# A change to a kernel

A Trainium2 kernel in raw Bass. Each change is traced through the code before it is run; then its result is given, and at the end why.

## The inputs

The reference program's inputs, by name, type and shape:

~~~text
L0_attn_src: float32 [4, 1024, 128]
L0_attn_ln1_g: float32 [128]
L0_attn_ln1_b: float32 [128]
L0_attn_ln2_g: float32 [128]
L0_attn_ln2_b: float32 [128]
L0_attn_W1: float32 [128, 512]
L0_attn_b1: float32 [512]
L0_attn_W2: float32 [512, 128]
L0_attn_b2: float32 [128]
L0_ffn_gate_w: float32 [8, 128]
L0_ffn_w1: float32 [8, 512, 128]
L0_ffn_b1: float32 [8, 512]
L0_ffn_w2: float32 [8, 128, 512]
L0_ffn_b2: float32 [8, 128]
L0_ffn_sw1: float32 [512, 128]
L0_ffn_sb1: float32 [512]
L0_ffn_sw2: float32 [128, 512]
L0_ffn_sb2: float32 [128]
L0_c: float32 [4, 128]
L0_wmod: float32 [128, 768]
~~~

## The kernel

This version passes the check below. Parts that the changes do not touch are left out, as marked.

~~~python
from contextlib import ExitStack
import concourse.bass as bass
from concourse import mybir
F32 = mybir.dt.float32
F16 = mybir.dt.float16
U8 = mybir.dt.uint8
BF16 = mybir.dt.bfloat16
I32 = mybir.dt.int32
ALU = mybir.AluOpType
ACT = mybir.ActivationFunctionType
AX = mybir.AxisListType
P = 128
D = 128
F = 512
B = 4
S = 1024
NT = 32
NU = 8
NX = 9
EPS = 1e-5
BIG = -1e9
TOKS = 256
CAP = NT * P + TOKS
ROW = D + 2
NTL = 2 * NT * P // TOKS + 7
SHARED = NX - 1
NSC = 16
NSTG = 2
NR, NY, NG, NM = 6, 4, 3, 14
NW = (NTL + 7) // 8
FIRST, ALIAS, COUNTS, EXPERTS = -22, 67, 83, 86
LATE = {3: dict(h2_T=57, gate=58, route_a=59, route_x=59, route_b=60, route_p=61, route_c=62, dispatch=62),
# ... lines 33 to 40 left out
SHARED_AT = [67, 68, 71, 73, 74, 75, 76, 77, 78, 79, 80, 81, 82, 83, 84, 85]
def steps(at, period=8, count=NU, late=None, later=0):
    out = {}
    for u in range(count):
        k = LATE[u][late] + later if late in LATE.get(u, ()) else at + period * u
        out.setdefault(k, []).append(u)
    return out
KEYS, VALUES, MAX_A, MAX_B, MAX_C = (steps(k, 4, 16) for k in (-8, -5, -2, -2, -1))
PAIRS = steps(-1, 2, NT)
AHEAD = 6
STATIC = {-20: 0, -15: 1, -11: 2}
LN1_A, LN1_N, LN1_B, LN1_C, LN1_D, RESIDUAL = (steps(k) for k in (-22, -19, -18, -16, -15, 9))
LN2_A, LN2_N, LN2_B = steps(12, late="ln2_a"), steps(13, late="ln2_n"), steps(14, late="ln2_b")
X1_T, X1_LO = steps(15, late="x1_T"), steps(16, late="x1_lo")
FF_1, FF_1B = steps(17, late="ff_1"), steps(19, late="ff_1b")
FF_R, FF_RB = steps(18, late="ff_r"), steps(20, late="ff_rb")
FF_2 = steps(21, late="ff_2")
LN3_A, LN3_N, LN3_B = steps(23, late="ln3_a"), steps(25, late="ln3_n"), steps(26, late="ln3_b")
LN4_A, LN4_N, LN4_B = steps(27, late="ln4_a"), steps(29, late="ln4_n"), steps(30, late="ln4_b")
PAYLOAD, H2_T = steps(32, late="payload"), steps(34, late="h2_T")
GATE, ROUTE_A, ROUTE_X = steps(35, late="gate"), steps(36, late="route_a"), steps(37, late="route_x")
ROUTE_B, ROUTE_P, ROUTE_C = steps(38, late="route_b"), steps(39, late="route_p"), steps(40, late="route_c")
DISPATCH = [steps(41 + t, late="dispatch", later=t) for t in range(4)]
ATT_A, ATT_B = steps(3, 2, NT), steps(4, 2, NT)
LOAD, SPLIT = steps(-8, 2, 2 + 2 * NX), steps(-6, 2, 2 + 2 * NX)
MODULATE, GATES = steps(-14, 1, B - 1), steps(3, 16, B)
NSH = 2 * NU
NQ = NSH + NTL
TILE = {SHARED_AT[q] if q < NSH else EXPERTS + q - NSH: q for q in range(NQ + 3)}
LAST = max(TILE)
def adaln_block_kernel(nc, src, c_t, wmod, ln1_g, ln1_b, ln2_g, ln2_b, aw1, ab1, aw2, ab2,
                       gate_t, w1_t, b1_t, w2_t, b2_r, out):
    ctx = ExitStack()
    with ctx:
        def sb(name, shape, dt=F32, stack=ctx):
            return stack.enter_context(nc.sbuf_tensor(name, shape, dt))
        def sem(name):
            return ctx.enter_context(nc.semaphore(name))
        V, A, T, G, Y = nc.vector, nc.scalar, nc.tensor, nc.gpsimd, nc.sync
        X = sb("X", [P, NT, D])
        H = sb("H", [P, NT, D])
        MOD = sb("MOD", [P, B, 7, D])
# ... lines 83 to 98 left out
        nidx = sb("nidx", [2, 1])
        stg = sb("stg", [P, NSTG, F])
        ident = sb("ident", [P, P])
        id16 = sb("id16", [P, P], F16)
        own = sb("own", [64, 64], F16)
        far = sb("far", [64, P], F16)
        edge = sb("edge", [P, 2, P], BF16)
# ... lines 106 to 110 left out
        PAY = sb("PAY", [P, 2, 4, 2, ROW], I32)
        RT = sb("RT", [P, 2, 4, 5, 8])
        OO = sb("OO", [P, 2, 2, 4, 8])
        MB = sb("MB", [P, 2, 4, 8], BF16)
        gs = sb("gs", [P, 2, 4, 4])
        gs8 = sb("gs8", [P, 2, 8])
        SLF = sb("SLF", [P, 2, 2, 4])
        SL = sb("SL", [P, 2, 2, 4], I32)
        CAR = sb("CAR", [P, 8])
        CARB = sb("CARB", [P, 8], BF16)
        TOK = sb("TOK", [P, NT, 2], I32)
        codes = sb("codes", [P, 8])
        eoff = sb("eoff", [P, 8])
        lower = sb("lower", [P, P], BF16)
        onesb = sb("onesb", [P, P], BF16)
# ... lines 126 to 130 left out
        ps = [ctx.enter_context(nc.psum_tensor(f"ps{i}", [P, 512], F32)) for i in range(8)]
        SM, ST, VO = ps[0:2], ps[2:4], ps[4]
        MISC = [*ps[5:8], VO, *SM, *ST]
# ... lines 134 to 143 left out
        att = ExitStack()
        PT = sb("PT", [P, 2, 2, F], F32, att)
        OS = sb("OS", [P, 2, 2, 2, 64], F32, att)
# ... lines 147 to 151 left out
        VW = sb("VW", [P, 2, 2, 2, D], F32, att)
        VP = sb("VP", [P, 2, 2, 8, 48], F32, att)
        hTh = sb("hTh", [P, 2, F], F16, att)
        hTl = sb("hTl", [P, 2, F], F16, att)
        QB = sb("QB", [P, 3, 8, 4, 2, 64], F16, att)
        KS = sb("KS", [P, 3, 2, 8, 256], F16, att)
# ... lines 158 to 162 left out
        tri = sb("tri", [1, 8, 8])
# ... lines 164 to 170 left out
        EID = sb("EID", [1, NW], I32)
# ... lines 172 to 174 left out
        RWI = sb("RWI", [1, 8 * NW], I32)
# ... lines 176 to 178 left out
        PADR = sb("PADR", [P, 2, ROW], I32)
        XM = sb("XM", [P, NTL, 2, 2], I32)
# ... lines 181 to 185 left out
        YB = sb("YB", [P, NT, D])
        keys_d = nc.dram_tensor("scr_keys", (3, 8, 2, 8, B * S), F16, kind="Internal").ap()
        queries_d = nc.dram_tensor("scr_queries", (16, 3, 8, 2, 8, 256), F16, kind="Internal").ap()
        values_d = nc.dram_tensor("scr_values", (B * S, D), F32, kind="Internal").ap()
        rows_d = nc.dram_tensor("scr_rows", (8 * CAP + TOKS, ROW), I32, kind="Internal").ap()
        back_d = nc.dram_tensor("scr_back", (2 * NT * P, D), F32, kind="Internal").ap()
        d_x = [sem(f"d_x{u}") for u in range(NU)]
        d_ct, d_wm, d_rows, d_small = sem("d_ct"), sem("d_wm"), sem("d_rows"), sem("d_small")
        d_stg = [sem(f"d_stg{i}") for i in range(NSTG)]
        d_hT = sem("d_hT")
        d_kept = sem("d_kept")
        d_keys = [sem(f"d_keys{i}") for i in range(3)]
        d_values = [sem(f"d_values{i}") for i in range(2)]
        d_max = sem("d_max")
        d_sent = [sem(f"d_sent{i}") for i in range(2)]
        d_pads, d_out = sem("d_pads"), sem("d_out")
        d_xt = [sem(f"d_xt{i}") for i in range(NR)]
        d_xm = [sem(f"d_xm{i}") for i in range(NM)]
        d_y = [sem(f"d_y{i}") for i in range(NY)]
        d_back = [sem(f"d_back{u}") for u in range(NU)]
        c_made = sem("c_made")
        MADE = {name: n + 1 for n, name in enumerate(
            "half id nidx own far onesb edge vp id16 ones lower tok codes gt iota tri padr".split())}
        m_full = [sem(f"m_full{i}") for i in range(8)]
        m_free = [sem(f"m_free{i}") for i in range(8)]
        s_sm, s_st, s_vo = sem("s_sm"), sem("s_st"), sem("s_vo")
        a_sig, a_b2, a_hi, a_split, a_exp, a_vp, a_os, a_pay, a_ex, a_far = (
            sem(f"a_{n}") for n in "sig b2 hi split exp vp os pay ex far".split())
        a_norm = [sem(f"a_norm{i}") for i in range(4)]
        s_dve = sem("s_dve")
        v_sig, v_silu, v_edge, v_b2, v_own, v_mod, v_gate, v_max, v_nm, v_rest, v_res = (
            sem(f"v_{n}") for n in "sig silu edge b2 own mod gate max nm rest res".split())
        v_lm, v_mb, v_slots, v_car, v_pad, v_eid, v_rwi, v_xT, v_g, v_y, v_out, v_x2 = (
            sem(f"v_{n}") for n in "lm mb slots car pad eid rwi xT g y out x2".split())
        v_seed = [sem(f"v_seed{i}") for i in range(4)]
        v_scaled = [sem(f"v_scaled{i}") for i in range(4)]
        v_shifted = [sem(f"v_shifted{i}") for i in range(4)]
        s_pool = sem("s_pool")
        p_split, p_xb, p_att, p_rest, p_tok = (
            sem(f"p_{n}") for n in "split xb att rest tok".split())
        p_rstd = [sem(f"p_rstd{i}") for i in range(4)]
        p_shifted = [sem(f"p_shifted{i}") for i in range(4)]
        def sent_back(u, c):
            first = NT * P * c + F * u
            return back_d[first:first + F, :].rearrange("(p t) d -> p t d", t=4)
        def bc(v):
            return v.unsqueeze(1).broadcast_to([P, 4, D])
        def unit(t, u):
            return t[:, 4 * u:4 * u + 4, :]
# ... lines 235 to 239 left out
        def staged(n):
            s = stg[:, n % NSTG, :]
            return s.rearrange("p (j d) -> p j d", d=D) if len(pieces[n][1].shape) == 3 else s
        bank_of = {}
        def bank(*use):
            return MISC[bank_of[use][0]]
        def full(*use):
            i, before = bank_of[use]
            return m_full[i], before + 1
        def freed(*use):
            i, before = bank_of[use]
            return m_free[i], before + 1
        def frees(*use):
            return m_free[bank_of[use][0]]
        def first_half(n):
            return n % 4 == 0
        def last_half(n):
            return n % 4 == 3
        def stored(n):
            return n // 2 + (2 if n % 2 and not last_half(n) else 1)
        def values_landed(n):
            return 16 * sum(3 if first_half(i) or last_half(i) else 2 for i in range(n % 2, n + 1, 2))
        def norm_on_scalar(u):
            return u < NU - 2
# ... lines 264 to 267 left out
        def turned(u):
            return unit(H, u).rearrange("p t d -> p (t d)").bitcast(F16).rearrange("p (h n) -> p h n", h=2)
        LAG = dict(first=0, rest=1, second=2, send=3)
        def tile_of(step, part):
            q = TILE.get(step, -1) - LAG[part]
            return q if 0 <= q < NQ else None
        def tensor_program():
            ring = [0, 1, 2]
            used = [0] * 8
            def hold(i, use):
                bank_of[use] = i, used[i]
                if used[i]:
                    T.wait_ge(m_free[i], used[i])
                used[i] += 1
                return MISC[i]
            def take(*use):
                ring.append(ring.pop(0))
                return hold(ring[-1], use)
            def fill(ins, *use):
                ins.then_inc(m_full[bank_of[use][0]], 1)
            def window(k):
                n, c = k // 4, k % 4
                return lambda rows, g: KS[0:rows, n % 3, c % 2, g, P * (c // 2):P * (c // 2) + P]
            def queries(k):
                n, c = k // 4, k % 4
                return lambda rows, g: QB[0:rows, n % 3, g, c].rearrange("p h q -> p (h q)")
            def beyond(k):
                return {0: 0, 15: 1}.get(k % 16)
            def scores(k):
# ... lines 297 to 300 left out
                for hf in range(2):
                    if k:
                        T.wait_ge(a_exp, 2 * (k - 1) + hf + 1)
                    if v is not None:
                        T.matmul(ST[hf][:].rearrange("p (g x) -> p g x", x=P), edge[:, v],
# ... lines 306 to 311 left out
            def weigh(k):
                T.wait_ge(a_exp, 2 * k + 2)
                T.wait_ge(a_vp, k // 2 + 1)
                if k:
                    T.wait_ge(a_os, k)
                for r in range(2):
                    for hh in range(2):
# ... lines 319 to 324 left out
            def smax(k):
                n, c = k // 4, k % 4
                keys, query, v = window(k), queries(k), beyond(k)
                if k == 0:
                    T.wait_ge(c_made, MADE["edge"])
                if c == 0:
                    if n < 3:
                        T.wait_ge(v_own, n + 1)
                        T.wait_ge(a_far, n + 1)
                    T.wait_ge(d_keys[n % 3], 96 * (n // 3 + 1))
                for hf in range(2):
                    if k:
                        T.wait_ge(v_max, 2 * (k - 1) + hf + 1)
                    if v is not None:
                        T.matmul(SM[hf][:].rearrange("p (g x) -> p g x", x=P), onesb[:],
# ... lines 340 to 345 left out
            def transposed(name, u, view):
                bk = take(name, u)
                for j in range(4):
                    t = T.transpose(bk[:, 128 * j:128 * j + 128], view[:, j, :], ident[:])
                fill(t, name, u)
            def layer1(name, u, j, w1, xhi, xlo):
                bk = take(name, u, j)
                cs = slice(128 * j, 128 * j + 128)
                T.matmul(bk[:], w1[0][:, cs], xhi, start=True, stop=False)
                T.matmul(bk[:], w1[0][:, cs], xlo, start=False, stop=False)
                fill(T.matmul(bk[:], w1[1][:, cs], xhi, start=False, stop=True), name, u, j)
            def layer2(name, u, rh, rl, w2, brow):
                bk = take(name, u)
                for t in range(4):
                    o = bk[:, 128 * t:128 * t + 128]
                    for j in range(4):
                        lh = rh[:, j, 128 * t:128 * t + 128]
                        ll = rl[:, j, 128 * t:128 * t + 128]
                        T.matmul(o, lh, w2[0][:, j, :], start=(j == 0), stop=False)
                        T.matmul(o, lh, w2[1][:, j, :], start=False, stop=False)
                        T.matmul(o, ll, w2[0][:, j, :], start=False, stop=False)
                    t = T.matmul(o, ones2[:], b2s[:, brow, :], start=False, stop=True)
                fill(t, name, u)
            def modulate(b):
                for hlf in range(2):
                    bk = take("mod", b, hlf)
                    if b == 0 and hlf == 0:
                        T.wait_ge(v_silu, 1)
                        T.wait_ge(d_wm, 16)
                    fill(T.matmul(bk[:, 0:384], sBc[:, b, :], wm[:, 384 * hlf:384 * hlf + 384], start=True, stop=True),
                         "mod", b, hlf)
            words = {}
            columns = {}
            def first_layer(q, xhi, xlo, weights):
                for half in range(2):
                    bk = hold(4 + 2 * (q % 2) + half, ("first", q, half))
                    for jj in range(2):
                        o = bk[:, TOKS * jj:TOKS * jj + TOKS]
                        wh, wl = weights(2 * half + jj)
                        T.matmul(o, wh, xhi, start=True, stop=False)
                        T.matmul(o, wh, xlo, start=False, stop=False)
                        t = T.matmul(o, wl, xhi, start=False, stop=True)
                    fill(t, "first", q, half)
# ... lines 389 to 401 left out
            def shared_first(q):
                u, cs = q // 2, slice(TOKS * (q % 2), TOKS * (q % 2) + TOKS)
                if q == 0:
                    T.wait_ge(p_split, len(pieces))
                T.wait_ge(*freed("h2T", u))
                first_layer(q, turned(u)[:, 0, cs], turned(u)[:, 1, cs],
                            lambda j: (w1h[:, SHARED, P * j:P * j + P], w1l[:, SHARED, P * j:P * j + P]))
            def shared_second(q):
                second_layer(q, lambda j: (w2c[:, SHARED, j, 0], w2c[:, SHARED, j, 1]), b2s[:, SHARED, :])
            def expert_first(q):
                i = q - NSH
                if i == 0:
                    T.wait_ge(v_eid, 1)
                if i % 8 == 0:
                    words[i // 8] = T.value_load(EID[0:1, i // 8:i // 8 + 1], min_val=0, max_val=2 ** 24 - 1)
                e = columns[i] = T.snap(((words[i // 8] >> 3 * (i % 8)) & 7) * 2 * F)
                T.wait_ge(d_xt[i % NR], 16 * (i // NR + 1))
                first_layer(q, xT[:, i % NR, 0, :], xT[:, i % NR, 1, :],
                            lambda j: [w[:, 256 * j:][:, bass.ds(e, 256)].bitcast(F16) for w in wflat1])
            def expert_second(q):
                e = T.snap(columns.pop(q - NSH) * 2)
                second_layer(q, lambda j: [w2f[:, 4 * D * j + 2 * D * hl:][:, bass.ds(e, 2 * D)].bitcast(F16)
                                           for hl in range(2)], b2f[:, bass.ds(e >> 3, 2 * D)].bitcast(F16))
# ... lines 425 to 524 left out
        def scalar_program():
            def high(name, u, hi):
                A.wait_ge(*full(name, u))
                A.activation(hi, bank(name, u)[:], ACT.Copy).then_inc(a_hi, 1)
                hi_count[name, u] = len(hi_count) + 1
            def normalise(ln, slot, u, o, view):
                A.wait_ge(p_rstd[ln], u + 1)
                for i in range(4):
                    z = A.activation(o[:, i, :], view[:, i, :], ACT.Identity, scale=vn[:, slot, i, 1:2],
                                     bias=nmean[:, slot, i:i + 1])
                z.then_inc(a_norm[ln], 1)
            def hidden1(name, u, j, rh, r, func, bias):
                A.wait_ge(*full(name, u, j))
                A.activation(r[:, j % 2, :], bank(name, u, j)[:], func, bias=bias[:, j:j + 1])
                A.activation(rh[:, j, :], bank(name, u, j)[:], func, bias=bias[:, j:j + 1]).then_inc(frees(name, u, j), 1)
            def ff_act(u, j):
                if u and j == 0:
                    A.wait_ge(*full("ff2", u - 1))
                if 4 * u + j >= 2:
                    w = 4 * u + j - 2
                    wu, wj = w // 4, w % 4
                    if wu < 6 and wj % 2:
                        A.wait_ge(p_rest, 2 * wu + wj // 2 + 1)
                    else:
                        A.wait_ge(v_rest, 2 * wu + wj // 2 + 1 if wu < 6 else 12 + 4 * (wu - 6) + wj + 1)
                hidden1("ff1", u, j, rh0, r32, ACT.Relu, ab1c)
            words = {}
            def gelus(q):
# ... lines 553 to 559 left out
                for half in range(2):
                    if q >= NG:
                        A.wait_ge(v_g, 2 * (q - NG) + half + 1)
                    A.wait_ge(*full("first", q, half))
                    for jj in range(2):
                        j = 2 * half + jj
                        bias = b1f[:, j:][:, bass.ds(e, 1)] if i >= 0 else b1c[:, SHARED, j:j + 1]
                        z = A.activation(g32[:, q % NG, TOKS * j:TOKS * j + TOKS],
                                         bank("first", q, half)[:, TOKS * jj:TOKS * jj + TOKS], ACT.Gelu, bias=bias)
                    z.then_inc(frees("first", q, half), 1)
            A.dma_start(ct[:], c_t).then_inc(d_ct, 16)
            for k in range(FIRST, LAST + 1):
                if k == ALIAS:
                    A.wait_ge(p_att, NT)
                if 0 <= k < 64:
                    for hf in range(2):
                        A.wait_ge(s_st, 2 * k + hf + 1)
                        A.activation(PT[:, k % 2, hf, :], ST[hf][:], ACT.Exp).then_inc(a_exp, 1)
                if 1 <= k <= 64:
                    n = k - 1
                    if n % 2 == 0 and n >= 4:
                        A.wait_ge(*full("att", n // 2 - 2))
                    A.wait_ge(s_vo, n + 1)
                    A.activation(OS[:, (n // 2) % 2, :, n % 2, :],
                                 VO[:, 0:P].rearrange("p (r q) -> p r q", r=2), ACT.Copy).then_inc(a_os, 1)
                for n in SPLIT.get(k, ()):
                    A.wait_ge(d_stg[n % NSTG], 16 * (n // NSTG + 1))
                    A.activation(pieces[n][1], staged(n), ACT.Copy).then_inc(a_split, 1)
                if k == -21:
                    A.wait_ge(d_ct, 16)
                    A.activation(sE[:], ct[:], ACT.Exp, scale=-1.0).then_inc(a_sig, 1)
                if k == -14:
                    A.wait_ge(d_small, 112)
                    A.activation(b2hi[:], b2row[:], ACT.Copy).then_inc(a_b2, 1)
                for m in PAIRS.get(k, ()):
                    n = m // 2
                    if m == 0:
                        A.wait_ge(c_made, MADE["vp"])
                    A.wait_ge(d_values[n % 2], values_landed(n))
                    if m >= 2:
                        A.wait_ge(s_vo, 2 * m - 2)
                    for w in range(2):
                        z = A.activation(VP[:, m % 2, w].rearrange("p i (a x) -> p i a x", a=3)[:, :, 0:3:2, 0:8],
                                         VW[:, n % 2, w, m % 2].rearrange("p (a i x) -> p i a x", a=2, x=8), ACT.Copy)
                    z.then_inc(a_vp, 1)
                if k in STATIC:
                    i = STATIC[k]
                    if i == 0:
                        A.wait_ge(c_made, MADE["far"])
                    A.activation(KS[0:64, i].rearrange("p a g (w x) -> p (a g w) x", x=P),
                                 far[:].unsqueeze(1).broadcast_to([64, 32, P]), ACT.Copy).then_inc(a_far, 1)
                for u in LN1_C.get(k, ()):
                    if u >= 2:
                        A.wait_ge(d_hT, 144 * (u - 1))
                    high("hT", u, hTh[:, u % 2, :])
                for u in X1_T.get(k, ()):
                    if u:
                        A.wait_ge(*full("ff1", u - 1, 3))
                    high("x1T", u, xh[:])
                for u in FF_1.get(k, ()):
# ... lines 620 to 624 left out
                for u in H2_T.get(k, ()):
                    A.wait_ge(*full("h2T", u))
                    A.activation(turned(u).rearrange("p h n -> p (h n)"), bank("h2T", u)[:].bitcast(F16),
                                 ACT.Copy).then_inc(frees("h2T", u), 1)
                for u in LN1_N.get(k, ()):
                    normalise(0, u, u, unit(H, u), unit(X, u))
# ... lines 631 to 659 left out
        def vector_program():
            count = 0
            def did(ins):
                nonlocal count
                count += 1
                ins.then_inc(s_dve, 1)
                return count
            def stats(ln, slot, view):
                for i in range(4):
                    z = V.bn_stats(st6[:, slot, i, :], view[:, i, :])
                V.wait_ge(s_dve, did(z))
                for i in range(4):
                    z = V.bn_aggr(mv[:, slot, i, :], st6[:, slot, i, :])
                V.wait_ge(s_dve, did(z))
                V.tensor_scalar(vn[:, slot, :, 0], mv[:, slot, :, 1], EPS, None, ALU.add).then_inc(v_seed[ln], 1)
            def normalise(ln, slot, u, o, view):
                V.wait_ge(p_rstd[ln], u + 1)
                for i in range(4):
                    z = V.tensor_scalar(o[:, i, :], view[:, i, :], vn[:, slot, i, 1:2], nmean[:, slot, i:i + 1],
                                        ALU.mult, ALU.add)
                normed[ln, u] = did(z)
            def scaled(ln, u, view, scale):
                if (ln, u) in normed:
                    V.wait_ge(s_dve, normed[ln, u])
                else:
                    V.wait_ge(a_norm[ln], u + 1)
                return V.tensor_tensor(view, view, scale, ALU.mult)
            def low(name, u, hi, lo):
                V.wait_ge(a_hi, hi_count[name, u])
                V.tensor_tensor(lo, bank(name, u)[:], hi, ALU.subtract).then_inc(frees(name, u), 1)
            def rest(u, j):
                V.wait_ge(*freed("ff1", u, j))
                V.tensor_tensor(rl0[:, j, :], r32[:, j % 2, :], rh0[:, j, :], ALU.subtract).then_inc(v_rest, 1)
            def tile_rest(q):
                if q >= NG:
                    V.wait_ge(*full("second", q - NG))
                for half in range(2):
                    cs = slice(2 * TOKS * half, 2 * TOKS * half + 2 * TOKS)
                    V.wait_ge(*freed("first", q, half))
                    V.wait_ge(s_dve, did(V.tensor_copy(gh[:, q % NG, cs], g32[:, q % NG, cs])))
                    V.tensor_tensor(gl[:, q % NG, cs], g32[:, q % NG, cs], gh[:, q % NG, cs],
                                    ALU.subtract).then_inc(v_g, 1)
# ... lines 702 to 722 left out
            for k in range(FIRST, LAST + 1):
# ... lines 724 to 876 left out
                for b in ([0] if k == -20 else [n + 1 for n in MODULATE.get(k, ())]):
                    for hlf in range(2):
                        V.wait_ge(*full("mod", b, hlf))
                        V.tensor_copy(MOD[:, b, 3 * hlf:3 * hlf + 3, :],
                                      bank("mod", b, hlf)[:, 0:384].rearrange("p (a d) -> p a d", d=D)).then_inc(
                            frees("mod", b, hlf), 1)
                    V.wait_ge(*freed("mod", b, 0))
                    V.wait_ge(*freed("mod", b, 1))
                    V.tensor_scalar(MOD[:, b, CA1, :], MOD[:, b, CA1, :], 1.0, None, ALU.add)
                    mod_done[b] = did(V.tensor_scalar(MOD[:, b, CB1, :], MOD[:, b, CB1, :], 1.0, None, ALU.add))
# ... lines 887 to 897 left out
                if k == -21:
                    V.wait_ge(a_sig, 1)
                    V.wait_ge(s_dve, did(V.tensor_scalar(sE[:], sE[:], 1.0, None, ALU.add)))
                    V.wait_ge(s_dve, did(V.reciprocal(sE[:], sE[:])))
                    V.wait_ge(s_dve, did(V.tensor_tensor(sT[:], ct[:], sE[:], ALU.mult)))
                    V.tensor_copy(sBc[:], sT[:].unsqueeze(2).broadcast_to([P, 4, P])).then_inc(v_silu, 1)
                if k == -14:
                    V.wait_ge(a_b2, 1)
                    V.wait_ge(c_made, MADE["nidx"])
                    V.wait_ge(s_dve, did(V.memset(b2s[:], 0.0)))
                    V.scalar_tensor_tensor(b2s[0:2], b2hi[:], nidx[:], b2row[:], ALU.mult, ALU.add).then_inc(v_b2, 1)
                    V.wait_ge(v_b2, 1)
                    V.memset(VW[0:32, 0, 0, 0], 0.0)
                    V.memset(VW[96:P, 1, 1, 1], 0.0).then_inc(v_edge, 1)
                if k in STATIC:
                    i = STATIC[k]
                    V.memset(KS[64:P, i], 1.0)
                    V.memset(QB[64:P, i], 0.0)
                    if i == 0:
                        V.wait_ge(c_made, MADE["own"])
                    V.tensor_copy(QB[0:64, i].rearrange("p g c h q -> p (g c h) q"),
                                  own[:].unsqueeze(1).broadcast_to([64, 64, 64])).then_inc(v_own, 1)
                if k == 4:
                    V.memset(CAR[:], 0.0)
                    V.memset(CARB[:], 0.0).then_inc(v_car, 1)
                for u in LN2_N.get(k, ()):
                    if not norm_on_scalar(u):
                        normalise(1, 8 + u, u, unit(H, u), unit(H, u))
# ... lines 926 to 940 left out
                q = tile_of(k, "rest")
# ... lines 942 to 952 left out
        def gpsimd_program():
            count = 0
            def did(ins):
                nonlocal count
                count += 1
                ins.then_inc(s_pool, 1)
                return count
            def select(tile, cond, fill, base_, pattern, cm):
                return G.affine_select(out=tile, in_=tile, compare_op=cond, fill=fill, base=base_, pattern=pattern,
                                       channel_multiplier=cm)
            def zeros_then(t, value=0.0):
                G.wait_ge(s_pool, did(G.memset(t, value)))
            def diag(t, base_=0):
                return select(t, ALU.not_equal, 1.0, base_, [[-1, t.shape[-1]]], 1)
            def rstd(ln, slot, u):
                y = vn[:, slot, :, 1]
                G.wait_ge(v_seed[ln], u + 1)
                minus = did(G.tensor_scalar(nmean[:, slot], mv[:, slot, :, 0], -1.0, None, ALU.mult))
                G.wait_ge(c_made, MADE["half"])
                z = did(G.tensor_tensor(y, vn[:, slot, :, 0], mhalf[:], ALU.pow))
                G.wait_ge(s_pool, max(minus, z))
                G.tensor_tensor(nmean[:, slot], nmean[:, slot], y, ALU.mult).then_inc(p_rstd[ln], 1)
            def rest(u, j):
                G.wait_ge(*freed("ff1", u, j))
                G.tensor_tensor(rl0[:, j, :], r32[:, j % 2, :], rh0[:, j, :], ALU.subtract).then_inc(p_rest, 1)
            G.memset(mhalf[:], -0.5).then_inc(c_made, 1)
            zeros_then(ident[:])
            diag(ident[:]).then_inc(c_made, 1)
            G.iota(nidx[:], pattern=[[0, 1]], base=0, channel_multiplier=-1,
                   allow_small_or_imprecise_dtypes=True).then_inc(c_made, 1)
            for k in range(FIRST, LAST + 1):
                if k == ALIAS:
                    G.wait_ge(p_att, NT)
                for u in FF_R.get(k, ()):
                    if u < 6:
# ... lines 988 to 993 left out
                for t in ATT_B.get(k, ()):
                    if t % 4 == 0:
                        G.wait_ge(d_kept, 16 * (t // 4 + 1))
                    G.wait_ge(*freed("att", t))
                    G.tensor_tensor(H[:, t, :], H[:, t, :], atile[:, t % 2, :], ALU.add).then_inc(p_att, 1)
                for u in LN1_A.get(k, ()):
                    rstd(0, u, u)
# ... lines 1001 to 1003 left out
                for u in RESIDUAL.get(k, ()):
                    G.wait_ge(v_gate, u // 2 + 1)
                    G.tensor_tensor(unit(X, u), unit(X, u), bc(MOD[:, u // 2, BA, :]), ALU.add).then_inc(p_xb, 1)
                for u in LN2_A.get(k, ()):
                    rstd(1, 8 + u, u)
# ... lines 1009 to 1018 left out
                for t in range(4):
                    for u in DISPATCH[t].get(k, ()):
                        if t == 0:
                            G.wait_ge(v_slots, u + 1)
                            G.wait_ge(a_pay, u + 1)
                            G.wait_ge(p_tok, u + 1)
                        for c in range(2):
                            G.indirect_dma_start(
                                rows_d, bass.IndirectOffsetOnAxis(ap=SL[:, u % 2, c, t:t + 1], axis=0),
                                PAY[:, u % 2, t, c, :], None).then_inc(d_sent[u % 2], 16)
                for n in SPLIT.get(k, ()):
                    G.wait_ge(a_split, n + 1)
                    G.tensor_tensor(pieces[n][2], staged(n), pieces[n][1], ALU.subtract).then_inc(p_split, 1)
                if k == -22:
                    zeros_then(own[:])
                    select(own[:], ALU.not_equal, 32768.0, 0, [[-1, 64]], 1).then_inc(c_made, 1)
                    zeros_then(far[:])
                    G.wait_ge(s_pool, did(select(far[:], ALU.is_ge, -32768.0, 0, [[1, P]], -1)))
                    select(far[:], ALU.is_ge, -32768.0, 64, [[-1, P]], 1).then_inc(c_made, 1)
                if k == -19:
                    G.memset(onesb[:], 1.0).then_inc(c_made, 1)
                    zeros_then(edge[:])
                    G.memset(edge[0:1, 0, 0:32], BIG)
                    G.memset(edge[0:1, 1, 96:P], BIG).then_inc(c_made, 1)
                if k == -14:
                    zeros_then(VP[:])
                    G.memset(VP[:].rearrange("p s w i (a x) -> p (s w i) a x", a=3)[:, :, 0:3:2, 8:9], 1.0).then_inc(c_made, 1)
                if k == -11:
                    zeros_then(id16[:])
                    diag(id16[:]).then_inc(c_made, 1)
                if k == 4:
                    zeros_then(ones2[:])
                    G.memset(ones2[0:2], 1.0).then_inc(c_made, 1)
                    zeros_then(lower[:], 1.0)
                    select(lower[:], ALU.is_gt, 0.0, 0, [[1, P]], -1).then_inc(c_made, 1)
                    G.iota(TOK[:].rearrange("p (u t) c -> p u t c", t=4), pattern=[[F, NU], [1, 4], [NT * P, 2]], base=0,
                           channel_multiplier=4).then_inc(c_made, 1)
# ... lines 1056 to 1059 left out
                    G.wait_ge(d_small, 112)
                    G.wait_ge(s_pool, did(G.tensor_copy(gth[:], gt32[:])))
                    G.tensor_tensor(gtl[:], gt32[:], gth[:], ALU.subtract).then_inc(c_made, 1)
                if k == 69:
# ... lines 1064 to 1069 left out
                    zeros_then(tri[:], 1.0)
                    select(tri[:], ALU.is_ge, 0.0, 0, [[1, 8], [-1, 8]], 0).then_inc(c_made, 1)
                    zeros_then(PADR[:], 0)
                    G.iota(PADR[:, :, D + 1:D + 2], pattern=[[0, 2], [0, 1]], base=2 * NT * P, channel_multiplier=1).then_inc(c_made, 1)
# ... lines 1074 to 1089 left out
        def sync_program():
            def fetch(i):
                if i >= NR:
                    Y.wait_ge(*full("first", NSH + i - NR, 1))
                r = Y.value_load(RWI[0:1, i:i + 1], min_val=0, max_val=8 * CAP)
                Y.dma_start_transpose(xT[:, i % NR], rows_d[bass.ds(r, TOKS), 0:D].bitcast(F16)).then_inc(d_xt[i % NR], 16)
                Y.dma_start(XM[:, i], rows_d[bass.ds(r, TOKS), D:D + 2].rearrange("(c p) w -> p c w", p=P)).then_inc(
                    d_xm[i % NM], 16)
# ... lines 1098 to 1111 left out
            for k in range(FIRST, LAST + 1):
                if k == ALIAS:
                    Y.wait_ge(p_att, NT)
                for n in MAX_C.get(k, ()):
                    Y.wait_ge(*freed("nm", n))
                    Y.dma_start(QB[120:121, n % 3].rearrange("p g c h q -> p (g c) (h q)"), nmT[:]).then_inc(d_max, 16)
                for u in LN1_D.get(k, ()):
                    if u:
                        Y.wait_ge(d_kept, 16 * u)
                        Y.wait_ge(d_hT, 144 * u)
                    Y.wait_ge(p_shifted[0], u + 1)
                    Y.dma_start(values_d[F * u:F * u + F, :].rearrange("(t p) d -> p t d", p=P), unit(H, u)).then_inc(d_kept, 16)
                    Y.wait_ge(*freed("hT", u))
                    for i, part in enumerate((hTl, hTh, hTh)):
                        Y.dma_start(keys_d[i, :, :, :, F * u:F * u + F].rearrange("d h g x -> (h g) d x"),
                                    part[:, u % 2, :]).then_inc(d_hT, 16)
                    for n in (2 * u, 2 * u + 1):
                        for i, part in enumerate((hTh, hTh, hTl)):
                            Y.dma_start(queries_d[n, i].rearrange("d h g x -> (h g) d x"),
                                        part[:, u % 2, 256 * (n % 2):256 * (n % 2) + 256]).then_inc(d_hT, 16)
                for n in KEYS.get(k, ()):
                    if n < 3:
                        Y.wait_ge(v_own, n + 1)
                    else:
                        Y.wait_ge(s_st, 8 * (n - 2))
                    Y.wait_ge(d_hT, 144 * stored(n))
                    for h in range(2):
                        rows_ = slice(64 + 32 * h, 88 + 32 * h)
                        Y.dma_start(QB[rows_, n % 3, :, :, h].rearrange("p g c q -> p (g c) q"),
                                    queries_d[n, :, :, h].rearrange("s d g (c q) -> (s d) (g c) q", q=64)
                                    ).then_inc(d_keys[n % 3], 16)
                        keys = keys_d[:, :, h].rearrange("s d g x -> (s d) g x")
                        for par in range(2):
                            x = 256 * n - 32 + 64 * par
                            lo = 32 if first_half(n) and par == 0 else 0
                            hi = 224 if last_half(n) and par == 1 else 256
                            Y.dma_start(KS[rows_, n % 3, par, :, lo:hi], keys[:, :, x + lo:x + hi]).then_inc(d_keys[n % 3], 16)
                for n in VALUES.get(k, ()):
                    if n < 2:
                        Y.wait_ge(v_edge, 1)
                    else:
                        Y.wait_ge(a_vp, 2 * n - 2)
                    Y.wait_ge(d_kept, 16 * stored(n))
                    for par in range(2):
                        x = 256 * n - 32 + 64 * par
# ... lines 1157 to 1200 left out
_ORDER = ["src", "c_t", "wmod", "ln1_g", "ln1_b", "ln2_g", "ln2_b", "aw1", "ab1", "aw2", "ab2",
          "gate_t", "w1_t", "b1_t", "w2_t", "b2_r"]
def kernel(**inputs):
# ... lines 1204 to 1210 left out
    b2 = np.concatenate([i["L0_ffn_b2"], i["L0_ffn_sb2"][None]])
# ... lines 1212 to 1224 left out
    for name in _ORDER:
        a = np.ascontiguousarray(laid[name])
        arrays[f"in_{name}"] = a
        args.append(nc.dram_tensor(f"in_{name}", a.shape, mybir.dt.from_np(a.dtype), kind="ExternalInput").ap())
    o = nc.dram_tensor("out_0", (4, 1024, 128), mybir.dt.float32, kind="ExternalOutput").ap()
# ... lines 1230 to 1233 left out
~~~

## The check

Each version is built for the chip and then run in the instruction-level simulator with its race detector on. The run must end, and the outputs must be finite and agree with the reference within bounds. A version can fail by a data race, a semaphore race, a deadlock, NaN or inf, wrong values, a read of memory that it has not written, or a refusal by the build. The simulator fills memory that was never written with NaN and refuses most reads of bytes that still belong to an earlier tile.

## Change 1, to the kernel above

~~~diff
--- before.py
+++ after.py
@@ -45,11 +45,14 @@
         k = LATE[u][late] + later if late in LATE.get(u, ()) else at + period * u
         out.setdefault(k, []).append(u)
     return out
-KEYS, VALUES, MAX_A, MAX_B, MAX_C = (steps(k, 4, 16) for k in (-8, -5, -2, -2, -1))
+VALUES, MAX_A, MAX_B, MAX_C = (steps(k, 4, 16) for k in (-5, -2, -2, -1))
+KEYS = {-15: [0], -14: [1], -13: [2], **{4 * n - 8: [n] for n in range(3, 16)}}
 PAIRS = steps(-1, 2, NT)
 AHEAD = 6
-STATIC = {-20: 0, -15: 1, -11: 2}
-LN1_A, LN1_N, LN1_B, LN1_C, LN1_D, RESIDUAL = (steps(k) for k in (-22, -19, -18, -16, -15, 9))
+MASKS, ZEROS = {-20: 0, -17: 1, -16: 2}, {-21: 0, -16: 1, -14: 2}
+LN1_A, LN1_N, LN1_B, LN1_C, LN1_D = (
+    {k + (8 * u if u > 1 else u): [u] for u in range(NU)} for k in (-22, -19, -18, -16, -15))
+RESIDUAL = steps(9)
 LN2_A, LN2_N, LN2_B = steps(12, late="ln2_a"), steps(13, late="ln2_n"), steps(14, late="ln2_b")
 X1_T, X1_LO = steps(15, late="x1_T"), steps(16, late="x1_lo")
 FF_1, FF_1B = steps(17, late="ff_1"), steps(19, late="ff_1b")
@@ -63,7 +66,7 @@
 DISPATCH = [steps(41 + t, late="dispatch", later=t) for t in range(4)]
 ATT_A, ATT_B = steps(3, 2, NT), steps(4, 2, NT)
 LOAD, SPLIT = steps(-8, 2, 2 + 2 * NX), steps(-6, 2, 2 + 2 * NX)
-MODULATE, GATES = steps(-14, 1, B - 1), steps(3, 16, B)
+MODULATE, GATES = steps(-12, 1, B - 1), steps(3, 16, B)
 NSH = 2 * NU
 NQ = NSH + NTL
 TILE = {SHARED_AT[q] if q < NSH else EXPERTS + q - NSH: q for q in range(NQ + 3)}
@@ -193,6 +196,7 @@
         d_ct, d_wm, d_rows, d_small = sem("d_ct"), sem("d_wm"), sem("d_rows"), sem("d_small")
         d_stg = [sem(f"d_stg{i}") for i in range(NSTG)]
         d_hT = sem("d_hT")
+        d_hq = [sem(f"d_hq{i}") for i in range(2)]
         d_kept = sem("d_kept")
         d_keys = [sem(f"d_keys{i}") for i in range(3)]
         d_values = [sem(f"d_values{i}") for i in range(2)]
@@ -205,12 +209,12 @@
         d_back = [sem(f"d_back{u}") for u in range(NU)]
         c_made = sem("c_made")
         MADE = {name: n + 1 for n, name in enumerate(
-            "half id nidx own far onesb edge vp id16 ones lower tok codes gt iota tri padr".split())}
+            "half id own far onesb edge nidx vp id16 ones lower tok codes gt iota tri padr".split())}
         m_full = [sem(f"m_full{i}") for i in range(8)]
         m_free = [sem(f"m_free{i}") for i in range(8)]
         s_sm, s_st, s_vo = sem("s_sm"), sem("s_st"), sem("s_vo")
-        a_sig, a_b2, a_hi, a_split, a_exp, a_vp, a_os, a_pay, a_ex, a_far = (
-            sem(f"a_{n}") for n in "sig b2 hi split exp vp os pay ex far".split())
+        a_sig, a_b2, a_hi, a_split, a_exp, a_vp, a_os, a_pay, a_ex = (
+            sem(f"a_{n}") for n in "sig b2 hi split exp vp os pay ex".split())
         a_norm = [sem(f"a_norm{i}") for i in range(4)]
         s_dve = sem("s_dve")
         v_sig, v_silu, v_edge, v_b2, v_own, v_mod, v_gate, v_max, v_nm, v_rest, v_res = (
@@ -221,8 +225,8 @@
         v_scaled = [sem(f"v_scaled{i}") for i in range(4)]
         v_shifted = [sem(f"v_shifted{i}") for i in range(4)]
         s_pool = sem("s_pool")
-        p_split, p_xb, p_att, p_rest, p_tok = (
-            sem(f"p_{n}") for n in "split xb att rest tok".split())
+        p_split, p_xb, p_att, p_rest, p_tok, p_zero = (
+            sem(f"p_{n}") for n in "split xb att rest tok zero".split())
         p_rstd = [sem(f"p_rstd{i}") for i in range(4)]
         p_shifted = [sem(f"p_shifted{i}") for i in range(4)]
         def sent_back(u, c):
@@ -330,7 +334,6 @@
                 if c == 0:
                     if n < 3:
                         T.wait_ge(v_own, n + 1)
-                        T.wait_ge(a_far, n + 1)
                     T.wait_ge(d_keys[n % 3], 96 * (n // 3 + 1))
                 for hf in range(2):
                     if k:
@@ -588,7 +591,7 @@
                 if k == -21:
                     A.wait_ge(d_ct, 16)
                     A.activation(sE[:], ct[:], ACT.Exp, scale=-1.0).then_inc(a_sig, 1)
-                if k == -14:
+                if k == -9:
                     A.wait_ge(d_small, 112)
                     A.activation(b2hi[:], b2row[:], ACT.Copy).then_inc(a_b2, 1)
                 for m in PAIRS.get(k, ()):
@@ -602,15 +605,11 @@
                         z = A.activation(VP[:, m % 2, w].rearrange("p i (a x) -> p i a x", a=3)[:, :, 0:3:2, 0:8],
                                          VW[:, n % 2, w, m % 2].rearrange("p (a i x) -> p i a x", a=2, x=8), ACT.Copy)
                     z.then_inc(a_vp, 1)
-                if k in STATIC:
-                    i = STATIC[k]
-                    if i == 0:
-                        A.wait_ge(c_made, MADE["far"])
-                    A.activation(KS[0:64, i].rearrange("p a g (w x) -> p (a g w) x", x=P),
-                                 far[:].unsqueeze(1).broadcast_to([64, 32, P]), ACT.Copy).then_inc(a_far, 1)
                 for u in LN1_C.get(k, ()):
                     if u >= 2:
-                        A.wait_ge(d_hT, 144 * (u - 1))
+                        A.wait_ge(d_hT, 48 * (u - 1))
+                        for i in range(2):
+                            A.wait_ge(d_hq[i], 48 * (u - 1))
                     high("hT", u, hTh[:, u % 2, :])
                 for u in X1_T.get(k, ()):
                     if u:
@@ -901,7 +900,7 @@
                     V.wait_ge(s_dve, did(V.reciprocal(sE[:], sE[:])))
                     V.wait_ge(s_dve, did(V.tensor_tensor(sT[:], ct[:], sE[:], ALU.mult)))
                     V.tensor_copy(sBc[:], sT[:].unsqueeze(2).broadcast_to([P, 4, P])).then_inc(v_silu, 1)
-                if k == -14:
+                if k == -9:
                     V.wait_ge(a_b2, 1)
                     V.wait_ge(c_made, MADE["nidx"])
                     V.wait_ge(s_dve, did(V.memset(b2s[:], 0.0)))
@@ -909,14 +908,16 @@
                     V.wait_ge(v_b2, 1)
                     V.memset(VW[0:32, 0, 0, 0], 0.0)
                     V.memset(VW[96:P, 1, 1, 1], 0.0).then_inc(v_edge, 1)
-                if k in STATIC:
-                    i = STATIC[k]
-                    V.memset(KS[64:P, i], 1.0)
-                    V.memset(QB[64:P, i], 0.0)
+                if k in MASKS:
+                    i = MASKS[k]
                     if i == 0:
                         V.wait_ge(c_made, MADE["own"])
+                        V.wait_ge(c_made, MADE["far"])
+                    V.wait_ge(p_zero, i + 1)
                     V.tensor_copy(QB[0:64, i].rearrange("p g c h q -> p (g c h) q"),
-                                  own[:].unsqueeze(1).broadcast_to([64, 64, 64])).then_inc(v_own, 1)
+                                  own[:].unsqueeze(1).broadcast_to([64, 64, 64]))
+                    V.tensor_copy(KS[0:64, i].rearrange("p a g (w x) -> p (a g w) x", x=P),
+                                  far[:].unsqueeze(1).broadcast_to([64, 32, P])).then_inc(v_own, 1)
                 if k == 4:
                     V.memset(CAR[:], 0.0)
                     V.memset(CARB[:], 0.0).then_inc(v_car, 1)
@@ -978,6 +979,15 @@
             G.memset(mhalf[:], -0.5).then_inc(c_made, 1)
             zeros_then(ident[:])
             diag(ident[:]).then_inc(c_made, 1)
+            zeros_then(own[:])
+            select(own[:], ALU.not_equal, 32768.0, 0, [[-1, 64]], 1).then_inc(c_made, 1)
+            zeros_then(far[:])
+            G.wait_ge(s_pool, did(select(far[:], ALU.is_ge, -32768.0, 0, [[1, P]], -1)))
+            select(far[:], ALU.is_ge, -32768.0, 64, [[-1, P]], 1).then_inc(c_made, 1)
+            G.memset(onesb[:], 1.0).then_inc(c_made, 1)
+            zeros_then(edge[:])
+            G.memset(edge[0:1, 0, 0:32], BIG)
+            G.memset(edge[0:1, 1, 96:P], BIG).then_inc(c_made, 1)
             G.iota(nidx[:], pattern=[[0, 1]], base=0, channel_multiplier=-1,
                    allow_small_or_imprecise_dtypes=True).then_inc(c_made, 1)
             for k in range(FIRST, LAST + 1):
@@ -1029,18 +1039,11 @@
                 for n in SPLIT.get(k, ()):
                     G.wait_ge(a_split, n + 1)
                     G.tensor_tensor(pieces[n][2], staged(n), pieces[n][1], ALU.subtract).then_inc(p_split, 1)
-                if k == -22:
-                    zeros_then(own[:])
-                    select(own[:], ALU.not_equal, 32768.0, 0, [[-1, 64]], 1).then_inc(c_made, 1)
-                    zeros_then(far[:])
-                    G.wait_ge(s_pool, did(select(far[:], ALU.is_ge, -32768.0, 0, [[1, P]], -1)))
-                    select(far[:], ALU.is_ge, -32768.0, 64, [[-1, P]], 1).then_inc(c_made, 1)
-                if k == -19:
-                    G.memset(onesb[:], 1.0).then_inc(c_made, 1)
-                    zeros_then(edge[:])
-                    G.memset(edge[0:1, 0, 0:32], BIG)
-                    G.memset(edge[0:1, 1, 96:P], BIG).then_inc(c_made, 1)
-                if k == -14:
+                if k in ZEROS:
+                    i = ZEROS[k]
+                    G.memset(QB[:, i], 0.0)
+                    G.memset(KS[:, i].bitcast(I32), 0x3C003C00).then_inc(p_zero, 1)
+                if k == -12:
                     zeros_then(VP[:])
                     G.memset(VP[:].rearrange("p s w i (a x) -> p (s w i) a x", a=3)[:, :, 0:3:2, 8:9], 1.0).then_inc(c_made, 1)
                 if k == -11:
@@ -1117,24 +1120,28 @@
                     Y.dma_start(QB[120:121, n % 3].rearrange("p g c h q -> p (g c) (h q)"), nmT[:]).then_inc(d_max, 16)
                 for u in LN1_D.get(k, ()):
                     if u:
+                        Y.wait_ge(d_hT, 48 * u)
+                        for i in range(2):
+                            Y.wait_ge(d_hq[i], 48 * u)
                         Y.wait_ge(d_kept, 16 * u)
-                        Y.wait_ge(d_hT, 144 * u)
+                    Y.wait_ge(*freed("hT", u))
+                    hi, lo = hTh[:, u % 2, :], hTl[:, u % 2, :]
+                    for i, part in enumerate((lo, hi, hi)):
+                        Y.dma_start(keys_d[i, :, :, :, F * u:F * u + F].rearrange("d h g x -> (h g) d x"), part).then_inc(
+                            d_hT, 16)
+                    for n in (2 * u, 2 * u + 1):
+                        for i, part in enumerate((hi, hi, lo)):
+                            Y.dma_start(queries_d[n, i].rearrange("d h g x -> (h g) d x"),
+                                        part[:, 256 * (n % 2):256 * (n % 2) + 256]).then_inc(d_hq[n % 2], 16)
                     Y.wait_ge(p_shifted[0], u + 1)
                     Y.dma_start(values_d[F * u:F * u + F, :].rearrange("(t p) d -> p t d", p=P), unit(H, u)).then_inc(d_kept, 16)
-                    Y.wait_ge(*freed("hT", u))
-                    for i, part in enumerate((hTl, hTh, hTh)):
-                        Y.dma_start(keys_d[i, :, :, :, F * u:F * u + F].rearrange("d h g x -> (h g) d x"),
-                                    part[:, u % 2, :]).then_inc(d_hT, 16)
-                    for n in (2 * u, 2 * u + 1):
-                        for i, part in enumerate((hTh, hTh, hTl)):
-                            Y.dma_start(queries_d[n, i].rearrange("d h g x -> (h g) d x"),
-                                        part[:, u % 2, 256 * (n % 2):256 * (n % 2) + 256]).then_inc(d_hT, 16)
                 for n in KEYS.get(k, ()):
                     if n < 3:
-                        Y.wait_ge(v_own, n + 1)
+                        Y.wait_ge(p_zero, n + 1)
                     else:
                         Y.wait_ge(s_st, 8 * (n - 2))
-                    Y.wait_ge(d_hT, 144 * stored(n))
+                    Y.wait_ge(d_hT, 48 * stored(n))
+                    Y.wait_ge(d_hq[n % 2], 48 * (n // 2 + 1))
                     for h in range(2):
                         rows_ = slice(64 + 32 * h, 88 + 32 * h)
                         Y.dma_start(QB[rows_, n % 3, :, :, h].rearrange("p g c q -> p (g c) q"),
~~~

### Trace

**Step 1. Hunks.**
- Schedule: `KEYS` is a literal (0, 1, 2 at -15, -14, -13). `STATIC` becomes `MASKS` and `ZEROS`. LN1 steps for u=1 move 7 earlier, u≥2 stay. `MODULATE` starts at -12.
- Semaphores: `d_hq[0..1]` and `p_zero` added, `a_far` removed, `MADE` reordered.
- `smax`: the `a_far` wait goes.
- ScalarE: `b2hi` moves to -9, the `KS[0:64]` fill goes, the `hTh` reuse wait is split three ways.
- VectorE: b2 block moves to -9. `KS`/`QB` memsets go, `p_zero` wait and the `KS[0:64]` copy arrive.
- GpSimd: `own`, `far`, `onesb`, `edge` before the loop; `QB`/`KS` memsets at `ZEROS`; `VP` at -12.
- Sync: LN1_D stores reordered and split over `d_hT`/`d_hq`; KEYS waits changed.

**Step 2. Do the `c_made` numbers match the increments?** GpSimd now issues: half 1, id 2, own 3, far 4, onesb 5, edge 6, nidx 7, then vp at k=-12 (8), id16 at -11 (9), the k=4 group from 10. The `MADE` string reads "half id own far onesb edge nidx vp id16 ones ...". They agree one for one. VectorE at mask 0 waits for 3 and 4; b2 waits 7; `smax` waits 6. `did` and `zeros_then` are defined above their new use.

**Step 3. Is the new memset legal and exact?** `KS[:, i]` is [128, 2, 8, 256] F16, and the bitcast makes the last dimension 128 I32 words. 0x3C003C00 is two F16 ones. An immediate is fp32 by the Trainium skill's page on scalar operands; the set bits span 29 down to 10, twenty bits, so the value survives a passage through fp32. The destination is SBUF, which GpSimd may write. `I32` is defined at the top.

**Step 4. Are all bytes of `QB` and `KS` written before use, and by whom?** Formerly VectorE wrote rows 64 to 127 and ScalarE wrote `KS` rows 0 to 63. Now GpSimd writes all 128 rows of slot i and then `.then_inc(p_zero, 1)` on the second memset. Does that increment cover the first? Each Q7 core starts instruction N+1 after its share of N, and completion needs all eight, so the second's completion implies the first's.

VectorE then waits `p_zero >= i + 1` and overwrites rows 0:64 of both; the merged `(a g w)` is 2·8·2 = 32, matching the broadcast. `v_own` sits on the `KS` copy, issued after the `QB` copy on the same queue. TensorE waits `v_own >= n + 1`, so the removed `a_far` wait has its replacement: the `KS` fill is now under `v_own`.

**Step 5. KEYS now waits `p_zero`, not `v_own`. Can the DMA race the VectorE copies?** The DMA rows are `slice(64 + 32*h, 88 + 32*h)`: 64 to 87 and 96 to 119. VectorE touches 0 to 63. These are disjoint, and the GpSimd memset of the slot is ordered by `p_zero >= n + 1`. For n=0, par 0, columns 0 to 31 keep the ones, as before.

Row 120 of `QB` is written in `MAX_C` after `freed("nm", n)`. The lines that make nm are partly left out, but it follows `smax` and hence `v_own` and `p_zero`.

**Step 6. Counts on `d_hT` and `d_hq`.** Per u there are three keys stores (48 on `d_hT`) and three queries stores for each of n=2u and 2u+1 (48 on `d_hq[0]` and 48 on `d_hq[1]`). After u: 48(u+1) each.
- n=0 at -15: `stored(0)=1`, 48; `d_hq[0]` 48. u=0 stores are issued in the same step, earlier in the loop.
- n=1 at -14: `stored(1)=2`, 96; u=1 LN1_D is at -14, before KEYS. `d_hq[1]` 48 is u=0. Keys reach column 288+256=544, so u=1 is needed and is awaited.
- n=2 at -13: 96 and `d_hq[0]` 96, both through u=1.
- n=5 at 12: `stored=4`, u=3 at 9. n=15 at 52: `stored=8`, u=7 at 41. `d_hq[1]` 48·8.

Can different increments meet one of these waits? Before u's stores, sync waits `d_hT >= 48*u` and both `d_hq >= 48*u`, so no later group is in flight before an earlier one has fully landed. For n=1, `d_hq[1] >= 48` is already met by the wait that precedes u=1's stores. This closes the skill's warning about two DMAs sharing a semaphore.

**Step 7. Reuse of `hTh`/`hTl`.** At u=2 (k=0) ScalarE waits 48 on all three, which are all nine u=0 stores; u=1's increments cannot come earlier. VectorE's `low` waits `a_hi`, so `hTl` follows the same waits. At u=7 the wait is 288, through u=5. Closed.

**Step 8. Sync order inside LN1_D.** `freed("hT", u)` now precedes the `p_shifted` wait. The transposes read the unit that `p_shifted` describes, so no circle arises there. `d_kept` still rises by 16 per u, with the `16*u` wait, and `ATT_B` still waits on it.

**Step 9. Do waits ahead of their producer's step make a cycle?** VectorE waits `p_zero >= 2` at -17, but GpSimd issues it at -16; it waits 3 at -16, issued at -14. GpSimd must reach -14 without needing anything VectorE issues after the mask. Printed GpSimd waits in this range: LN1_A's `v_seed[0]` at -22 and -21, matching the early statistics; the next LN1_A is u=2 at -6. ZEROS itself waits for nothing.

One possible edge is the u=1 shift at LN1_B, k=-17: it plausibly waits `v_scaled`, from VectorE's own LN1_B at -17. If that scaling were coded after the mask block there would be a cycle; before it there is none. The VectorE lines 724 to 876, 887 to 897 and 926 to 940 and GpSimd lines 1001 to 1003 are left out, so this rests on unseen lines and no fault can be claimed. Mask 2 at -16 is less exposed: u=1's scaling at -17 is already past and the printed GpSimd waits have nothing after it.

Mask 0 at -20 needs `p_zero` 1, which follows the two rstd calls; these need VectorE only through -21. That is sound.

**Step 10. Banks and modulation.** The ring gives mod 0 banks 0 and 1, hT0 bank 2, hT1 bank 0, then mod 1 banks 1 and 2, if steps order the takes so. VectorE frees in the same order: -20, -15, -14, -12. `MOD` for b=1 is first wanted by u=2 scaling at -2, after -12. The tensor loop is left out, but `bank_of` follows whatever order it uses.

**Step 11. The moved b2 block.** `a_b2` and its consumer are both at -9; `nidx` is 7, before the loop. `v_edge` comes at -9, and VALUES first waits on it at -5. `VP` is filled at -12 and first used at -1 under `MADE["vp"]`. Semaphores: two net additions to about 142, below the 256 on the core, of which some are reserved.

**Step 12. Weighing.** No printed line breaks. The riskiest new access is the KEYS DMA into slot 0 under `p_zero`, closed by `Y.wait_ge(p_zero, n + 1)` and the disjoint rows. The residual risk is a hang at k=-17, should unseen VectorE order put the mask ahead of the u=1 scaling. The forecast is that the version passes.

Verdict before the run: it passes the check (chance of passing: 77 in 100).

### Result

The version passed the check.

## Why change 1 passed

A near version failed with a data race:

~~~text
RaceCondition: Serialization hazard (Pool instruction with Q7 core 4 writing SBUF partitions 64-79 then Pool instruction with Q7 core 0 writing SBUF partitions 64-79): the earlier instruction is Pool instruction #24 and engine Pool is only synchronized with Pool instructions through #23 when the current instruction issues; two Q7 cores both reading, or both writing, the same 16 SBUF partitions at the same time can corrupt data and hang the Pool engine (seen on trn2 hardware). Make the Pool engine wait for the earlier instruction's completion before it issues the current one.
Earlier instruction:
[cut]
~~~

From that version to this one:

~~~diff
--- before.py
+++ after.py
@@ -914,4 +914,5 @@
                         V.wait_ge(c_made, MADE["own"])
                         V.wait_ge(c_made, MADE["far"])
+                    V.wait_ge(p_zero, i + 1)
                     V.tensor_copy(QB[0:64, i].rearrange("p g c h q -> p (g c h) q"),
                                   own[:].unsqueeze(1).broadcast_to([64, 64, 64]))
@@ -1041,6 +1042,6 @@
                 if k in ZEROS:
                     i = ZEROS[k]
-                    G.memset(QB[64:P, i], 0.0)
-                    G.memset(KS[64:P, i].bitcast(I32), 0x3C003C00).then_inc(p_zero, 1)
+                    G.memset(QB[:, i], 0.0)
+                    G.memset(KS[:, i].bitcast(I32), 0x3C003C00).then_inc(p_zero, 1)
                 if k == -12:
                     zeros_then(VP[:])
~~~

The fragile place is GpSimd's fill of the `QB` and `KS` slots, which has no wait of its own after the preceding Pool instruction. `G.memset(QB[:, i], 0.0)` keeps it right. Starting at partition 0 over all 128 partitions, it gives each Q7 core the same 16 partitions as its full-height neighbours, and one core runs its shares in order.

The near version wrote `QB[64:P, i]` and `KS[64:P, i]`. Cores are counted from the start partition, so core 0 wrote partitions 64-79, which the message names for the later instruction. The earlier one had core 4 there, so it started at 0. At k = -21 the neighbour is likely `rstd`'s last `tensor_tensor` on `nmean`, issued right after `G.wait_ge(s_pool, max(minus, z))`. That fits "#24" with synchronization "through #23", though the message does not name the pair.

The rule comes from the message. The GPSIMD skill page adds that consecutive Pool instructions are no barrier between cores.

Widening to all rows makes Pool also write rows 0 to 63, which VectorE then overwrites. `V.wait_ge(p_zero, i + 1)` orders that; leaving it out of this version is not run. In the original kernel VectorE did the start-64 memsets.

On a chip. No chip run of this version is shown, and a pass in the simulator leaves that open.

The trace in hindsight. Step 4 came nearest to the fault, though step 12 weighed the risk elsewhere: it tied VectorE's copies to `p_zero` and noted that a Q7 core starts its next instruction after its own share. It did not compare start partitions with the preceding Pool instruction, the near version's fault, so the risk was closed only in part. Step 9 left the LN1_B order open and took "need VectorE only through -21" from statistics calls not printed; step 10's bank-freeing order and step 5's nm order also rest on left-out lines. The pass settles step 9's feared hang at k=-17 for the simulator.

To carry over. When fills move to GpSimd, compare each operand's start partition with the Pool instruction just before it: if the starts differ and partitions overlap, a completion wait on Pool is needed between them.
